# A change to a kernel

A Trainium2 kernel in raw Bass. Each change is traced through the code before it is run; then its result is given, and at the end why.

## The inputs

The reference program's inputs, by name, type and shape:

~~~text
x: float32 [8, 256, 128]
ctx_1024: float32 [8, 1601, 128]
itok_BxSx64_0_2047: int32 [8, 256, 64]
L0_xattn_Wq: float32 [128, 128]
L0_xattn_bq: float32 [128]
L0_xattn_Wkv: float32 [128, 256]
L0_xattn_bkv: float32 [256]
L0_xattn_Wo: float32 [128, 128]
L0_xattn_bo: float32 [128]
L0_ffn_w1: float32 [8, 352, 128]
L0_ffn_w2: float32 [8, 128, 352]
L0_ffn_w3: float32 [8, 352, 128]
L0_ffn_new_w1: float32 [1, 352, 128]
L0_ffn_new_w2: float32 [1, 128, 352]
L0_ffn_new_w3: float32 [1, 352, 128]
L0_ffn_gate_weight: float32 [8, 128]
L0_ffn_new_gate_weight: float32 [1, 128]
L0_ffn_gate_bias: float32 [1]
L1_xattn_W_q: float32 [128, 128]
L1_xattn_W_kv_down: float32 [128, 128]
L1_xattn_W_kv_up: float32 [256, 128]
L1_xattn_W_out: float32 [128, 128]
L1_ffn_gate_w: float32 [8, 128]
L1_ffn_w_gate: float32 [8, 128, 176]
L1_ffn_w_up: float32 [8, 128, 176]
L1_ffn_w_down: float32 [8, 176, 128]
L1_ffn_sw_gate: float32 [128, 176]
L1_ffn_sw_up: float32 [128, 176]
L1_ffn_sw_down: float32 [176, 128]
L1_ffn_shared_gate_w: float32 [1, 128]
~~~

## The kernel

This version passes the check below. Parts that the changes do not touch are left out, as marked.

~~~python
import numpy as np
import concourse.bass as bass
from concourse import mybir
from contextlib import ExitStack
P = 128
NB, NQ, D = 8, 256, 128
NS = NQ // P
NK = 1601
NK1 = 256
NIDX = 64
H, HD = 16, 8
NP = H // 2
SLOT = 64
KC = (NK + P - 1) // P
KLAST = NK - (KC - 1) * P
# ... lines 16 to 24 left out
NE = 9
I0, I1 = 352, 176
F0, F1 = NE * I0, NE * I1
NC0, NC1 = (F0 + P - 1) // P, (F1 + P - 1) // P
NEG = -1e30
CWP = 32
CWR = 2 * CWP + NE
NPS = 6
# ... lines 33 to 38 stand in the diff
def build(nc, x, ctx_in, itok, Wq, bq, Wkv, bkv, Wo, bo, w1, w2, w3, nw1, nw2, nw3, gw, ngw, gb,
          Wq1, Wd1, Wu1, Wout1, gw1, wg, wu, wd, swg, swu, swd, sgw, out):
    f32, bf16, i32, u32 = mybir.dt.float32, mybir.dt.bfloat16, mybir.dt.int32, mybir.dt.uint32
    ALU, ACT, AX = mybir.AluOpType, mybir.ActivationFunctionType, mybir.AxisListType.X
    k_parts = nc.dram_tensor("k_parts", [3, P, NK], bf16, kind="Internal").ap()
    k1_parts = nc.dram_tensor("k1_parts", [3, P, NK1], bf16, kind="Internal").ap()
    with ExitStack() as es:
        def sb(name, shape, dt=f32):
            return es.enter_context(nc.sbuf_tensor(name, shape, dt))
# ... lines 48 to 54 left out
        gb_bc = sb("gb_bc", [P, NE])
        gT = [sb("gT0", [P, NE]), sb("gT1", [P, NE])]
        gT_nat = [sb("g_nat0", [NE, P]), sb("g_nat1", [NE, P])]
        w1T, w3T, w2T = sb("w1T", [P, F0]), sb("w3T", [P, F0]), sb("w2T", [P, NC0, D])
        wg_sb, wu_sb, wd_sb = sb("wg_sb", [P, F1]), sb("wu_sb", [P, F1]), sb("wd_sb", [P, NC1, D])
        sel = [sb("sel0", [CWR, F0], bf16), sb("sel1", [CWR, F1], bf16)]
# ... lines 61 to 66 left out
        xn, xnT = sb("xn", [P, NS, D]), sb("xnT", [P, NQ])
        stats, mv = sb("stats", [P, NS, 6]), sb("mv", [P, NS, 2])
        veps, rstd, neg_half = (sb(n, [P, NS, 1]) for n in ("veps", "rstd", "neg_half"))
        big = sb("big", [P, 8192])
        onehot = big[:, :].bitcast(bf16).rearrange("p (q r) -> p q r", r=P)
        kf, kres = big[:, 0:NK], big[:, 1602:1602 + NK]
        kpart = [big[:, 3204 + 802 * t:3204 + 802 * (t + 1)].bitcast(bf16)[:, 0:NK] for t in range(3)]
        w1_nat = big[:, 0:NC0 * P].rearrange("p (c d) -> p c d", d=P)
        w3_nat = big[:, 4096:4096 + NC0 * P].rearrange("p (c d) -> p c d", d=P)
        kst = sb("kst", [P, NP, NK + 1], bf16)
        w2_nat = kst[:, :, :].rearrange("p a k -> p (a k)").bitcast(f32)[:, 0:F0]
        k1st = sb("k1st", [P, NP, NK1], bf16)
        vaug, v1aug = sb("vaug", [P, KC, H, V1]), sb("v1aug", [P, KC1, H, V1])
        ctx_sb, ctxT = sb("ctx_sb", [P, KC, D]), sb("ctxT", [P, NK])
        cT = sb("cT", [P, NK1])
        kpart1 = [sb(f"kpart1_{t}", [P, NK1], bf16)[:, :] for t in range(3)]
        qs, qres = sb("qs", [P, NS, H, HD]), sb("qres", [P, NS, H, HD])
# ... lines 84 to 90 stand in the diff
        kf1, kres1 = probs[:, 2, 0:NK1], probs[:, 2, NK1:2 * NK1]
        oT = sb("oT", [P, NQ])
        raw = sb("raw", [P, NS, H, V1])
        att, attT = sb("att", [P, NS, H, HD]), sb("attT", [P, NQ])
# ... lines 95 to 98 left out
        cntT = sb("cntT", [P, KC1, NQ])
        maskT, maskq = sb("maskT", [P, KC1, NQ], bf16), sb("maskq", [P, NS, NK1], bf16)
        lz, le, ls = sb("lz", [P, NS, NE]), sb("le", [P, NS, NE]), sb("ls", [P, NS, NE])
        lneg, lsum, lrec = sb("lneg", [P, NS]), sb("lsum", [P, NS]), sb("lrec", [P, NS])
        top, topi, topf = sb("top", [P, NS, 8]), sb("topi", [P, NS, 8], u32), sb("topf", [P, NS, 8])
        wden, wrec, wtop = sb("wden", [P, NS]), sb("wrec", [P, NS]), sb("wtop", [P, NS, 2])
# ... lines 105 to 111 stand in the diff
        ob = psum("ob", 512)
        quarter = [a0[:, 0:512], a0[:, 512:1024], a1[:, 0:512], a1[:, 512:1024]]
        gu_bank = quarter[0:3]
        cb_bank = bs[0:2]
# ... lines 116 to 121 left out
        def sem(name):
            s = es.enter_context(nc.semaphore(name))
            if first_sem[0] is None:
                first_sem[0] = s.num
            last_sem[0] = s.num
            return s
        last_sem = [None]
        ctx_in_s, x_in, idx_in, kst_in, k1st_in = (sem(n) for n in ("ctx_in", "x_in", "idx_in", "kst_in", "k1st_in"))
        kw_done, kw1_done = sem("kw_done"), sem("kw1_done")
# ... lines 131 to 137 stand in the diff
        mulv, mulp = sem("mulv"), sem("mulp")
        idxf_ready, idxT_psum, idxt_ready, qres_ready, onehot_ready, onehotv_ready, cnt_psum, cnt_ready, maskq_psum, maskq_ready = (
            sem(n) for n in ("idxf_ready", "idxT_psum", "idxt_ready", "qres_ready", "onehot_ready", "onehotv_ready", "cnt_psum", "cnt_ready", "maskq_psum", "maskq_ready"))
        gate_psum, lz_ready, le_ready, cwp_ready, cwT_psum, cwT_ready = (
            [sem(f"{n}{k}") for k in range(2)] for n in ("gate_psum", "lz_ready", "le_ready", "cwp_ready", "cwT_psum", "cwT_ready"))
        gu_ready, th_ready, gt_done, hu_done, cb_ready, hid_ready, down_done = (
            [sem(f"{n}{k}") for k in range(2)] for n in ("gu_ready", "th_ready", "gt_done", "hu_done", "cb_ready", "hid_ready", "down_done"))
        ctxT_psum, ctxT_ready, side_psum, side_act = (sem(n) for n in ("ctxT_psum", "ctxT_ready", "side_psum", "side_act"))
        side1_psum, side1_act = sem("side1_psum"), sem("side1_act")
        kp_ready, kres_ready, kp1_ready, kres1_ready = sem("kp_ready"), sem("kres_ready"), sem("kp1_ready"), sem("kres1_ready")
        dve_step, pool_step, act_step = sem("dve_step"), sem("pool_step"), sem("act_step")
        w_in, w2_in, stage_psum, stage_dve, stage_act, const_ready, pre_dve, kst_one, pre_bv, pre_psum, pre_bo, sel_zero, sel_part, sel_done = (
            sem(n) for n in ("w_in", "w2_in", "stage_psum", "stage_dve", "stage_act", "const_ready", "pre_dve", "kst_one", "pre_bv", "pre_psum", "pre_bo", "sel_zero", "sel_part", "sel_done"))
        xo_free = sem("xo_free")
        met = sem("met")
        round_sems = range(first_sem[0], last_sem[0] + 1)
        go = [sem(f"go{k}") for k in range(4)]
        out_stored = sem("out_stored")
# ... lines 156 to 159 left out
        class Steps:
# ... lines 161 to 167 left out
            def link(self, ins):
                self.do(ins)
                self.wait()
        block = es.enter_context(nc.Block())
        w1b = [(w1T, w1_nat), (w3T, w3_nat)]
        stages = []
        for dst, nat in w1b:
            for c in range(0, NC0, 4):
                src = [nat[0:rows(k, F0), k, :] for k in range(c, min(c + 4, NC0))]
                width = sum(rows(k, F0) for k in range(c, min(c + 4, NC0)))
                stages.append((dst[:, c * P:c * P + width], src))
        for c in range(0, NC0 - 1, 4):
            stages.append((w2T[:, c:c + 4, :].rearrange("p c d -> p (c d)"), [w2_nat[:, k * P:(k + 1) * P] for k in range(c, c + 4)]))
        stages.append((w2T[0:rows(NC0 - 1, F0), NC0 - 1, :], [w2_nat[:, (NC0 - 1) * P:F0]]))
# ... lines 182 to 187 left out
        def _(sp):
# ... lines 189 to 191 left out
            def load_ctx(b):
                sp.dma_start(ctx_sb[:, 0:KC - 1, :],
                             ctx_in[b, 0:(KC - 1) * P, :].rearrange("a (c p) d -> p (a c) d", p=P)).then_inc(ctx_in_s, 16)
                sp.dma_start(ctx_sb[0:KLAST, KC - 1, :],
                             ctx_in[b, (KC - 1) * P:NK, :].rearrange("a k d -> (a k) d")).then_inc(ctx_in_s, 16)
            def spread(parts, scratch, dst, done, filled, ready):
                for t in range(3):
                    sp.wait_ge(ready, t + 1)
                    sp.dma_start(scratch[t], parts[t]).then_inc(done, 16)
                    sp.wait_ge(done, 16 * (t + 1))
                    src = scratch[t].rearrange("(a h d) k -> h d a k", h=2, d=HD)
                    for hh in range(2):
                        for term in range(NT):
                            if KPART[term] == t:
                                r = SLOT * hh + HD * term
                                sp.dma_start(dst[r:r + HD, :, 0:src.shape[3]], src[hh]).then_inc(filled, 16)
# ... lines 208 to 238 left out
            sp.wait_ge(kst_one, 2)
            spread(kpart, k_parts, kst, kw_done, kst_in, kp_ready)
            spread(kpart1, k1_parts, k1st, kw1_done, k1st_in, kp1_ready)
# ... lines 242 to 254 left out
            with sp.Fori(0, NB) as i:
# ... lines 256 to 264 left out
                spread(kpart, k_parts, kst, kw_done, kst_in, kp_ready)
                sp.wait_ge(att_done, 2)
                spread(kpart1, k1_parts, k1st, kw1_done, k1st_in, kp1_ready)
                sp.wait_ge(x_ready, 4)
# ... lines 269 to 275 stand in the diff
        START, LEAD, LAG = 10, 12, 3
        fills0 = [("q", 0)]
        for x in range(NX):
            p, c = divmod(x, KC)
# ... lines 280 to 282 left out
            if c == Q_AT and p + 1 < NP:
                fills0.append(("q", p + 1))
        fills0.append(("c", NP - 1))
        fills1 = [("q", 0)]
        for p in range(NP):
            fills1 += [("e", 2 * p), ("e", 2 * p + 1)]
            if p + 1 < NP:
                fills1.append(("q", p + 1))
            if p >= 2:
                fills1.append(("c", p - 2))
# ... lines 293 to 298 stand in the diff
            return probs[:, x % NPS, :].rearrange("p (h q) -> p h q", h=2)
        @block.tensor
        def _(pe):
# ... lines 302 to 311 left out
            def all_queries(n, layer):
                pe.wait_ge(qst_ready, n)
                for half in range(2):
                    for k in range(8):
                        p, s = divmod(half * 8 + k, NS)
                        m = pe.transpose(all_bank[layer][half][:, k * P:(k + 1) * P],
                                         qst[:, s, 2 * p:2 * p + 2, :].rearrange("p h r -> p (h r)"), identb[:, :])
                    m.then_inc(all_psum, 1)
            def index_T():
                pe.wait_ge(idxf_ready, 1)
                pe.transpose(quarter[3][:, NQ:NQ + P], idx_f[:, :, :].rearrange("p s k -> p (s k)"), ident[:, :]).then_inc(idxT_psum, 1)
# ... lines 323 to 335 left out
            def attend_out(layer, w):
                pe.wait_ge(atT_ready, layer + 1)
# ... lines 338 to 356 stand in the diff
                for s in range(NS):
                    m = pe.matmul(bs[e % 3][:, s * 2 * V1:(s + 1) * 2 * V1], oT[:, s * P:(s + 1) * P], comb[:, :],
                                  start=True, stop=True)
                m.then_inc(b_rdy, 1)
            def scores(x):
                e = fill0["e", x]
                p, c = divmod(x, KC)
                kn = rows(c, NK)
# ... lines 365 to 368 left out
                pe.matmul(bs[e % 3][0:kn, :], kst[:, p, c * P:c * P + kn], qb[:, p % 2, :, :].rearrange("p h q -> p (h q)"),
                          start=True, stop=True).then_inc(b_ready, 1)
            def weigh(g):
                p, j = divmod(g, NG)
                last = min(2 * j + 1, KC - 1)
                pe.wait_ge(b_read, fill0["e", KC * p + last] + 1)
                if j == 0 and p >= 1:
                    pe.wait_ge(oT_ready, p)
                for c in range(2 * j, last + 1):
                    kn = rows(c, NK)
                    for hh in range(2):
                        q = QD * (2 * hh + c % 2)
                        m = pe.matmul(ob[q:q + V1, 0:NQ], vaug[0:kn, c, 2 * p + hh, :],
                                      probs[0:kn, (KC * p + c) % NPS, hh * NQ:(hh + 1) * NQ],
                                      start=(j == 0), stop=(c + 2 >= KC), skip_group_check=True, tile_position=(0, q))
# ... lines 384 to 394 stand in the diff
                        pair_queries(n, fill0[kind, n], m_ready, b_ready, b_read)
                    elif kind == "c":
                        if n == NP - 1:
                            for g in range(weighed[0], NP * NG):
                                weigh(g)
# ... lines 400 to 408 stand in the diff
                pe.drain().then_inc(att_done, 1)
            def context_T(g, read, n):
                if g == 0:
                    pe.wait_ge(ctx_in_s, 32)
                    pe.wait_ge(read, n)
                for c in range(4 * g, min(4 * g + 4, KC)):
                    kn = rows(c, NK)
                    m = pe.transpose(quarter[g][:, (c % 4) * P:(c % 4) * P + kn], ctx_sb[0:kn, c, :], ident[0:kn, 0:kn])
                m.then_inc(ctxT_psum, 1)
            def count(q0, q1):
                if q0 == 0:
                    pe.wait_ge(onehot_ready, NP)
                    pe.wait_ge(onehotv_ready, NP)
# ... lines 422 to 429 left out
            def mask_T():
                pe.wait_ge(x_ready, 2)
                for n in range(NS * KC1):
                    s, c = divmod(n, KC1)
                    m = pe.transpose(ob[:, :].bitcast(bf16)[:, n * P:(n + 1) * P], maskT[:, c, s * P:(s + 1) * P], identb[:, :])
                m.then_inc(maskq_psum, 1)
            def attention1():
                pe.wait_ge(maskq_ready, 1)
                pe.wait_ge(side_act, 8)
                def max_pair(p):
                    bank = (a0, a1)[p % 2]
# ... lines 441 to 444 left out
                    for hh in range(2):
                        o = SLOT * hh
                        cols = bank[:, hh * 512:(hh + 1) * 512].rearrange("p (s k) -> p s k", s=NS)
                        for s in range(NS):
                            pe.matmul(cols[:, s, :], identb[:, :], maskq[:, s, :], start=True, stop=False)
                            m = pe.matmul(cols[:, s, :], qa[o:o + SLOT, p, s, :], k1st[o:o + SLOT, p, :], start=False, stop=True)
# ... lines 451 to 475 left out
                for kind, n in fills1:
# ... lines 477 to 482 left out
                    elif kind == "e":
                        scores1(n)
                        if n % 2 == 1 and n // 2 + 3 < NP:
                            max_pair(n // 2 + 3)
                        if n == NX1 - 1:
                            weigh1(NP - 2)
                    else:
                        if n == NP - 1:
                            weigh1(NP - 1)
                        combine(n, fill1[kind, n], oT1_ready, b1_ready, b1_read)
                pe.drain().then_inc(att_done, 1)
            def next_keys(g):
# ... lines 495 to 498 left out
                n = min(MMAX, NK - g * MMAX)
                pe.matmul(side_bank[g % 2][:, 0:n], wkv_sb[:, 0:D], ctxT[:, g * MMAX:g * MMAX + n],
                          start=True, stop=True).then_inc(side_psum, 1)
            def next_values(g0, g1):
                for g in range(g0, g1):
                    pe.wait_ge(side_act, g + 3)
                    for c in range(4 * g, min(4 * g + 4, KC)):
                        kn = rows(c, NK)
# ... lines 507 to 512 left out
            def next_keys1():
                pe.wait_ge(side1_act, 1)
                pe.matmul(side_bank[1][:, 0:NK1], wu1T[:, 0:D], cT[:, :], start=True, stop=True).then_inc(side1_psum, 1)
                for c in range(KC1):
                    m = pe.matmul(side_bank[0][:, c * P:(c + 1) * P], cT[:, c * P:(c + 1) * P], wu1T[:, D:2 * D], start=True, stop=True)
# ... lines 518 to 524 stand in the diff
                m.then_inc(gate_psum[l], 1)
                if l == 0:
                    count(COUNT[3], P)
                def gate_up(c):
                    if c >= 3:
                        pe.wait_ge(hu_done[l], c - 2)
                    n = rows(c, ftot)
                    pe.matmul(gu_bank[c % 3][0:n, 0:NQ], wga[:, c * P:c * P + n], xnT[:, :], start=True, stop=True)
                    pe.matmul(gu_bank[c % 3][0:n, NQ:2 * NQ], wua[:, c * P:c * P + n], xnT[:, :], start=True, stop=True).then_inc(gu_ready[l], 1)
                def weights(c):
                    if c >= 2:
                        pe.wait_ge(hid_ready[l], c - 1)
                    n = rows(c, ftot)
                    pe.matmul(cb_bank[c % 2][0:n, 0:NQ], sel[l][:, c * P:c * P + n], cwT[:, :], start=True, stop=True).then_inc(cb_ready[l], 1)
                def down(c):
                    pe.wait_ge(hid_ready[l], c + 1)
                    n = rows(c, ftot)
                    for s in range(NS):
                        m = pe.matmul(ob[:, s * P:(s + 1) * P], hid[0:n, c % 4, s * P:(s + 1) * P], wda[0:n, c, :],
                                      start=(c == 0 and s == 0), stop=(c == nch - 1), skip_group_check=True)
                    m.then_inc(down_done[l], 1)
                if l == 0:
                    next_keys(0)
                else:
                    next_latent1()
# ... lines 550 to 581 stand in the diff
            for g, (dst, srcs) in enumerate(stages):
                if g >= 4:
                    pe.wait_ge((stage_dve, stage_act)[g % 2], (g - 4) // 2 + 1)
# ... lines 585 to 589 left out
                m.then_inc(stage_psum, 1)
            for k in range(2):
                pe.wait_ge((stage_dve, stage_act)[k], (len(stages) + 1 - k) // 2)
# ... lines 593 to 595 left out
            for g in range(4):
                context_T(g, stage_dve, 1)
# ... lines 598 to 631 left out
        def _(act):
            steps = Steps(act, act_step)
            def copy(o, i):
                return act.activation(o, i, ACT.Copy)
            def all_queries(n, layer):
                for half in range(2):
                    act.wait_ge(all_psum, n + half + 1)
                    copy(qa[:, 4 * half:4 * half + 4, :, :].rearrange("p a s q -> p (a s q)"), all_bank[layer][half]).then_inc(all_read, 1)
            def pair_queries(p, e, b_rdy, b_rd):
                act.wait_ge(b_rdy, e + 1)
                act.activation(qb[0:SLOT, p % 2, 0, :], bsb[e % 3][0:SLOT, 0:NQ], ACT.Copy)
                copy(qb[SLOT:P, p % 2, 1, :], bsb[e % 3][SLOT:P, 0:NQ]).then_inc(b_rd, 1)
            def evacuate(p, pv, o_rdy, count):
                act.wait_ge(pv, count)
                copy(oT[:, :], ob[:, 0:NQ]).then_inc(o_rdy, 1)
# ... lines 647 to 650 left out
            def attention0():
                for kind, n in fills0:
# ... lines 653 to 659 left out
                    else:
# ... lines 661 to 665 left out
                        act.activation(probs[0:kn, n % NPS, :], bs[e % 3][0:kn, :], ACT.Exp).then_inc(b_read, 1)
                        if c == O_AT and p >= 1:
                            evacuate(p - 1, pv_done, oT_ready, NG * p)
            def attention1():
                all_queries(0, 1)
                for kind, n in fills1:
# ... lines 672 to 678 left out
                    else:
# ... lines 680 to 682 left out
                        act.activation(probs[:, n % NPS, :], bs[e % 3][:, :], ACT.Exp).then_inc(b1_read, 1)
                        if n % 2 == 0 and n >= 4:
                            evacuate(n // 2 - 2, pv1_done, oT1_ready, n // 2 - 1)
            def next_keys(g):
                n = min(MMAX, NK - g * MMAX)
                act.wait_ge(side_psum, g + 1)
                act.activation(kf[:, g * MMAX:g * MMAX + n], side_bank[g % 2][:, 0:n], ACT.Identity,
                               bias=bk_col[:, 0:1]).then_inc(side_act, 1)
            def key_part(g):
                n = min(MMAX, NK - g * MMAX)
                act.wait_ge(side_act, g + 1)
                m = copy(kpart[0][:, g * MMAX:g * MMAX + n], kf[:, g * MMAX:g * MMAX + n])
                if g == 3:
                    m.then_inc(kp_ready, 1)
            def next_values():
                for g in range(4):
                    act.wait_ge(side_psum, g + 5)
                    nc_ = min(4, KC - 4 * g)
                    kn = rows(4 * g, NK)
                    copy(vaug[0:kn, 4 * g:4 * g + nc_, :, 0:HD],
                         side_bank[g % 2][0:kn, 0:nc_ * P].rearrange("p (c h d) -> p c h d", c=nc_, h=H)).then_inc(side_act, 1)
            def next_keys1():
                act.wait_ge(side1_psum, 1)
                copy(cT[:, :], side_bank[0][:, 0:NK1]).then_inc(side1_act, 1)
                act.wait_ge(side1_psum, 2)
                copy(kf1, side_bank[1][:, 0:NK1]).then_inc(side1_act, 1)
                act.wait_ge(side1_act, 2)
                copy(kpart1[0], kf1).then_inc(kp1_ready, 1)
                act.wait_ge(side1_psum, 3)
                copy(v1aug[:, :, :, 0:HD], side_bank[0][:, 0:NK1].rearrange("p (c h d) -> p c h d", c=KC1, h=H)).then_inc(side1_act, 1)
            def experts(l):
                nch, ftot = ((NC0, F0), (NC1, F1))[l]
                act.wait_ge(lz_ready[l], 1)
                act.activation(le[:, :, :], lz[:, :, :], ACT.Exp).then_inc(le_ready[l], 1)
# ... lines 717 to 720 left out
                for c in range(nch):
# ... lines 722 to 724 left out
                        act.wait_ge(gt_done[l], c - 2)
                    act.activation(th[0:n, c % 3, :], gu_bank[c % 3][0:n, 0:NQ], ACT.Tanh, scale=0.5).then_inc(th_ready[l], 1)
                    if l == 0 and 4 <= c < 7:
# ... lines 728 to 742 stand in the diff
                next_keys(g)
            for g in range(4):
                key_part(g)
# ... lines 746 to 759 left out
        def _(dve):
            def norm_stats(src, st):
# ... lines 762 to 767 left out
                dve.tensor_scalar(veps[:, :, :], mv[:, :, 1:2], EPS, None, ALU.add).then_inc(mv_ready, 1)
            def norm_apply(n, src):
                dve.wait_ge(rstd_ready, n)
                for s in range(NS):
                    m = dve.tensor_scalar(xn[:, s, :], src[:, s, :], mv[:, s, 0:1], rstd[:, s, :], ALU.subtract, ALU.mult)
                m.then_inc(ln_ready, 1)
            def norm_T(n, dst, last):
                dve.wait_ge(xT_psum, n)
                if last:
                    dve.wait_ge(idxT_psum, 1)
                    dve.tensor_copy(idx_t[:, :], quarter[3][:, NQ:NQ + P]).then_inc(idxt_ready, 1)
                dve.tensor_copy(dst, norm_bank[not last][:, 0:NQ]).then_inc(xT_ready, 1)
# ... lines 780 to 787 left out
            def scale_queries(n, layer, st):
                st.do(dve.memset(qst[:, :, :, KROWS:MROWS], 0.0))
                dve.wait_ge(q_psum, n)
                if layer == 0:
                    st.link(dve.scalar_tensor_tensor(out=qs[:, :, :, :].rearrange("p s h d -> p s (h d)"),
                                                     in0=q_bank[0][:, 0:NQ].rearrange("p (s n) -> p s n", s=NS), scalar=SCALE,
                                                     in1=bqs[:, :].unsqueeze(1).to_broadcast([P, NS, D]),
                                                     op0=ALU.mult, op1=ALU.add))
                else:
                    st.link(dve.tensor_scalar(qs[:, :, :, :], q_bank[1][:, 0:NQ].rearrange("p (s h d) -> p s h d", s=NS, h=H),
                                              SCALE, None, ALU.mult))
            def high_parts(st):
                st.link(dve.tensor_copy(qst[:, :, :, 0:8], qs[:, :, :, :]))
                return dve.tensor_tensor(qres[:, :, :, :], qs[:, :, :, :], qst[:, :, :, 0:8], ALU.subtract)
            def low_parts(st):
                st.link(dve.tensor_copy(qst[:, :, :, 8:16], qres[:, :, :, :]))
# ... lines 804 to 806 left out
            def attend_out(layer, xin, xout, st):
                dve.wait_ge((b_read, b1_read)[layer], (len(fills0), len(fills1))[layer])
                st.link(dve.reciprocal(rec[:, :, :], raw[:, :, :, HD]))
                dve.tensor_tensor(att[:, :, :, :], raw[:, :, :, 0:HD], rec[:, :, :].unsqueeze(3).to_broadcast([P, NS, H, HD]),
                                  ALU.mult).then_inc(at_ready, 1)
                dve.wait_ge(atT_psum, layer + 1)
                dve.tensor_copy(attT[:, :], quarter[0][:, 0:NQ]).then_inc(atT_ready, 1)
                dve.wait_ge(o_psum, layer + 1)
                dve.tensor_tensor(xout[:, :, :], quarter[2][:, 0:NQ].rearrange("p (s d) -> p s d", s=NS), xin[:, :, :],
                                  ALU.add).then_inc(x_ready, 1)
# ... lines 817 to 842 stand in the diff
                    if p < NP:
                        dve.wait_ge(pair_ready, p + 1)
                        dve.tensor_reduce(mx1[:, p, :, :].rearrange("p h s -> p (h s)"), (a0, a1)[p % 2][:, :].rearrange("p (n k) -> p n k", k=NK1),
                                          AX, ALU.max, negate=True).then_inc(pair_read, 1)
                    if p >= 2:
                        x = KC1 * (p - 2)
# ... lines 849 to 868 stand in the diff
                    st.link(dve.tensor_scalar(lz[:, :, 8:9], le[:, :, 8:9], 1.0, None, ALU.add))
                n = (NE, 8)[l]
                for s in range(NS):
                    st.do(dve.max(top[:, s, :], ls[:, s, 0:n]))
                st.wait()
                for s in range(NS):
                    st.do(dve.max_index(topi[:, s, :], top[:, s, :], ls[:, s, 0:n]))
                st.do(dve.tensor_tensor(wden[:, :], top[:, :, 0], top[:, :, 1], ALU.add))
                st.wait()
                if l == 0:
                    st.link(dve.tensor_scalar(wden[:, :], wden[:, :], 1e-20, None, ALU.add))
# ... lines 880 to 885 stand in the diff
                st.wait()
                st.do(dve.tensor_tensor(cwr[:, :, 0:n], cw[:, :, 0:n], cw2[:, :, 0:n], ALU.add))
                if l == 1:
                    st.do(dve.reciprocal(cwr[:, :, 8:9], lz[:, :, 8:9]))
                st.wait()
                st.link(dve.tensor_scalar(cw[:, :, :], cwr[:, :, :], 0.5, None, ALU.mult))
                st.link(dve.tensor_copy(cwp[:, :, 0:NE], cw[:, :, :]))
                st.link(dve.tensor_tensor(cwr[:, :, :], cw[:, :, :], cwp[:, :, 0:NE], ALU.subtract))
                st.link(dve.tensor_copy(cwp[:, :, CWP:CWP + NE], cwr[:, :, :]))
                dve.tensor_tensor(cwp[:, :, 2 * CWP:2 * CWP + NE], cwr[:, :, :], cwp[:, :, CWP:CWP + NE], ALU.subtract).then_inc(cwp_ready[l], 1)
            def next_context():
                for g in range(4):
                    n = min(MMAX, NK - g * MMAX)
                    dve.wait_ge(ctxT_psum, g + 1)
                    dve.tensor_copy(ctxT[:, g * MMAX:g * MMAX + n], quarter[g][:, 0:n]).then_inc(ctxT_ready, 1)
            def take_counts(st):
                dve.wait_ge(cnt_psum, 1)
                for s in range(NS):
                    st.do(dve.tensor_copy(cntT[:, :, s * P:(s + 1) * P].rearrange("p c q -> p q c"),
                                          cnt_bank[s][:, 0:P * KC1].rearrange("p (q c) -> p q c", c=KC1)))
                st.wait()
# ... lines 907 to 946 stand in the diff
                if l == 1:
                    dve.wait_ge(xo_free, 1)
                dve.tensor_tensor(xout[:, :, :], ob[:, 0:NQ].rearrange("p (s d) -> p s d", s=NS), xin[:, :, :], ALU.add).then_inc(x_ready, 1)
                dve.wait_ge(x_ready, 2 * l + 2)
            st = Steps(dve, dve_step)
            for l in range(2):
                dve.memset(sel[l][:, :], 0.0).then_inc(sel_zero, 1)
            for g, (dst, srcs) in enumerate(stages):
                if g % 2 == 0:
# ... lines 956 to 964 stand in the diff
            dve.memset(qst[:, :, :, :], 0.0).then_inc(pre_dve, 1)
            dve.memset(cwp[:, :, :], 0.0).then_inc(pre_dve, 1)
# ... lines 967 to 972 left out
            st.do(dve.tensor_scalar(bqs[:, :], bqs[:, :], SCALE, None, ALU.mult))
            next_context()
            dve.wait_ge(pre_psum, 1)
            dve.tensor_tensor(bo_bc[:, :], bs[0][:, 0:D], bo_bc[:, :], ALU.add).then_inc(pre_bo, 1)
            dve.wait_ge(x_in, 16)
# ... lines 978 to 983 stand in the diff
            with dve.Fori(0, NB):
                st = Steps(dve, dve_step)
# ... lines 986 to 992 left out
                st.link(high_parts(st))
# ... lines 994 to 1000 left out
        def _(pool):
# ... lines 1002 to 1004 left out
            def next_x():
# ... lines 1006 to 1008 left out
                st.link(pool.tensor_tensor(x0b[:, :, :], xs[0][:, :, :], bo_bc[:, :].unsqueeze(1).to_broadcast([P, NS, D]), ALU.add))
            def next_indices():
                pool.wait_ge(idxt_ready, 1)
                st.link(pool.tensor_scalar(idx_hi[:, :], idx_t[:, :], float(P), None, ALU.is_ge))
                st.link(pool.tensor_copy(idx_c[:, :, 1], idx_hi[:, :]))
                st.link(pool.tensor_scalar(idx_c[:, :, 0], idx_t[:, :], float(P), None, ALU.is_lt))
                st.link(pool.tensor_scalar(idx_hi[:, :], idx_hi[:, :], float(P), None, ALU.mult))
                st.link(pool.tensor_tensor(idx_lo[:, :], idx_t[:, :], idx_hi[:, :], ALU.subtract))
            def low_parts():
                pool.wait_ge(qres_ready, 1)
                st.link(pool.tensor_copy(qst[:, :, :, 8:16], qres[:, :, :, :]))
                st.link(pool.tensor_tensor(qst[:, :, :, 16:24], qres[:, :, :, :], qst[:, :, :, 8:16], ALU.subtract))
                st.link(pool.tensor_copy(qst[:, :, :, 24:40], qst[:, :, :, 0:16]))
                pool.tensor_copy(qst[:, :, :, 40:48], qst[:, :, :, 0:8]).then_inc(qst_ready, 1)
            def max_parts(src, p, ready, st):
                def col(t):
                    return qst[:, :, 2 * p:2 * p + 2, KROWS + t]
                st.link(pool.tensor_copy(col(0), src))
                st.link(pool.tensor_tensor(nmr[:, :, :], src, col(0), ALU.subtract))
                st.link(pool.tensor_copy(col(1), nmr[:, :, :]))
                pool.tensor_tensor(col(2), nmr[:, :, :], col(1), ALU.subtract).then_inc(ready, 1)
                pool.wait_ge(ready, p + 1)
            def attention0(st):
                for p in range(NP):
                    pool.wait_ge(nm_ready, p + 1)
# ... lines 1034 to 1037 left out
            def attention1(st):
                for p in range(NP + 1):
# ... lines 1040 to 1042 left out
                    if p >= 1:
                        x = KC1 * (p - 1) + 1
                        pool.wait_ge(b1_read, fill1["e", x] + 1)
                        pool.tensor_tensor(pair_rows(x), pair_rows(x), cntT[:, 1, :].unsqueeze(1).to_broadcast([P, 2, NQ]),
                                           ALU.mult).then_inc(mulp, 1)
            def split(src, res, parts, ready, res_ready):
                pool.wait_ge(ready, 1)
                pool.tensor_tensor(res, src, parts[0], ALU.subtract).then_inc(res_ready, 1)
                pool.wait_ge(res_ready, 1)
                pool.tensor_copy(parts[1], res).then_inc(ready, 1)
                pool.wait_ge(ready, 2)
                pool.tensor_tensor(parts[2], res, parts[1], ALU.subtract).then_inc(ready, 1)
# ... lines 1055 to 1075 left out
            for l, width, ftot in ((0, I0, F0), (1, I1, F1)):
# ... lines 1077 to 1081 left out
                pool.affine_select(out=part, in_=part, compare_op=ALU.is_ge, fill=0.0, base=width - 1,
                                   pattern=[[-1, ftot]], channel_multiplier=width).then_inc(sel_part, 1)
                pool.wait_ge(sel_part, l + 1)
# ... lines 1085 to 1125 left out
~~~

## The check

Each version is built for the chip and then run in the instruction-level simulator with its race detector on. The run must end, and the outputs must be finite and agree with the reference within bounds. A version can fail by a data race, a semaphore race, a deadlock, NaN or inf, wrong values, a read of memory that it has not written, or a refusal by the build. The simulator fills memory that was never written with NaN and refuses most reads of bytes that still belong to an earlier tile.

## Change 1, to the kernel above

~~~diff
--- before.py
+++ after.py
@@ -33,6 +33,7 @@
 NHV = 6
 QD = 32
 TWO_ONES = float(np.array([1.0, 1.0], np.float32).view(np.uint16)[1::2].copy().view(np.float32)[0])
+NM = 4
 MMAX = 512
 def rows(c, total):
     return min(P, total - c * P)
@@ -84,7 +85,7 @@
         qst = sb("qst", [P, NS, H, SLOT], bf16)
         qa = sb("qa", [P, NP, NS, P], bf16)
         qb = sb("qb", [P, 2, 2, NQ], bf16)
-        mx = sb("mx", [P, 2, NS, 2, 2])
+        mx = sb("mx", [P, 2, NS, 2, NM])
         mx1 = sb("mx1", [P, NP, 2, NS])
         nm, nmr = sb("nm", [P, 2, NS, 2]), sb("nmr", [P, NS, 2])
         probs = sb("probs", [P, NPS, 512])
@@ -105,7 +106,8 @@
         cw, cw2, cwr = sb("cw", [P, NS, NE]), sb("cw2", [P, NS, NE]), sb("cwr", [P, NS, NE])
         cwp = sb("cwp", [P, NS, CWR], bf16)
         cwT = sb("cwT", [CWR, NQ], bf16)
-        th, gt, hu = (big[:, 5632 + 768 * k:5632 + 768 * (k + 1)].rearrange("p (n q) -> p n q", q=NQ) for k in range(3))
+        th, gt = (big[:, 5632 + 768 * k:5632 + 768 * (k + 1)].rearrange("p (n q) -> p n q", q=NQ) for k in range(2))
+        hu = probs[:, 3:6, :].rearrange("p a (b q) -> p (a b) q", b=2)
         hid = probs[:, 0:2, :].rearrange("p a (b q) -> p (a b) q", b=2)
         a0, a1 = psum("a0", 1024), psum("a1", 1024)
         bs = [psum(f"b{k}", 512) for k in range(3)]
@@ -131,7 +133,7 @@
         mv_ready, rstd_ready, ln_ready, xT_psum, xT_ready = (sem(n) for n in ("mv_ready", "rstd_ready", "ln_ready", "xT_psum", "xT_ready"))
         q_psum, qst_ready, all_psum, all_read = (sem(n) for n in ("q_psum", "qst_ready", "all_psum", "all_read"))
         at_ready, atT_psum, atT_ready, o_psum, x_ready = (sem(n) for n in ("at_ready", "atT_psum", "atT_ready", "o_psum", "x_ready"))
-        half_ready, half_read, nm_ready, m_ready = sem("half_ready"), sem("half_read"), sem("nm_ready"), sem("m_ready")
+        part_ready, part_read, nm_ready, m_ready = sem("part_ready"), sem("part_read"), sem("nm_ready"), sem("m_ready")
         b_ready, b_read, pv_done, oT_ready, att_done = (sem(n) for n in ("b_ready", "b_read", "pv_done", "oT_ready", "att_done"))
         pair_ready, pair_read, m1_ready = sem("pair_ready"), sem("pair_read"), sem("m1_ready")
         b1_ready, b1_read, pv1_done, oT1_ready = (sem(n) for n in ("b1_ready", "b1_read", "pv1_done", "oT1_ready"))
@@ -269,7 +271,8 @@
                 sp.dma_start(out[bass.ds(i, 1)].rearrange("a (s p) d -> p (a s) d", p=P), xs[4][:, :, :]).then_inc(out_stored, 16)
                 close()
             sp.wait_ge(out_stored, 16)
-        NH0 = NP * 2 * NS * 2
+        NH0 = NP * NS * NM
+        PARTS = NS * NM
         NG = (KC + 1) // 2
         NX, NX1 = NP * KC, NP * KC1
         Q_AT, O_AT, C_AT = KC - 3, 1, 5
@@ -293,6 +296,8 @@
         fills1 += [("c", NP - 2), ("c", NP - 1)]
         COUNT = (20, 36, 96, 108)
         fill0, fill1 = ({f: n for n, f in enumerate(fills)} for fills in (fills0, fills1))
+        def weighted(c):
+            return max(0, min(c, 2 * (c - 3) + 1))
         def group(x):
             return NG * (x // KC) + x % KC // 2
         def pair_rows(x):
@@ -338,19 +343,17 @@
                 for s in range(NS):
                     m = pe.matmul(quarter[2][:, s * P:(s + 1) * P], attT[:, s * P:(s + 1) * P], w, start=True, stop=True)
                 m.then_inc(o_psum, 1)
-            def max_half(k):
-                u, half = divmod(k, 2)
-                p, r = divmod(u, 4)
-                hh, s = divmod(r, 2)
-                o = SLOT * hh
+            def max_part(k):
+                u, j = divmod(k, NM)
+                p, s = divmod(u, NS)
                 if k >= 2:
-                    pe.wait_ge(half_read, k - 1)
-                bank = (a0, a1)[half]
-                for k0 in range(0, 1024, MMAX):
-                    n = min(MMAX, NK - half * 1024 - k0)
-                    m = pe.matmul(bank[:, k0:k0 + n], qa[o:o + SLOT, p, s, :],
-                                  kst[o:o + SLOT, p, half * 1024 + k0:half * 1024 + k0 + n], start=True, stop=True)
-                m.then_inc(half_ready, 1)
+                    pe.wait_ge(part_read, k - 1)
+                n = min(MMAX, NK - j * MMAX)
+                for hh in range(2):
+                    o = SLOT * hh
+                    m = pe.matmul((a0, a1)[k % 2][:, hh * MMAX:hh * MMAX + n], qa[o:o + SLOT, p, s, :],
+                                  kst[o:o + SLOT, p, j * MMAX:j * MMAX + n], start=True, stop=True)
+                m.then_inc(part_ready, 1)
             def combine(p, e, o_rdy, b_rdy, b_rd):
                 pe.wait_ge(o_rdy, p + 1)
                 pe.wait_ge(b_rd, e - 2)
@@ -384,11 +387,11 @@
                 m.then_inc(pv_done, 1)
             def attention0():
                 done = [0]
-                def halves(upto):
+                def parts(upto):
                     while done[0] < min(upto, NH0):
-                        max_half(done[0])
+                        max_part(done[0])
                         done[0] += 1
-                halves(START)
+                parts(START)
                 weighed = [0]
                 for kind, n in fills0:
                     if kind == "q":
@@ -400,9 +403,9 @@
                         combine(n, fill0[kind, n], oT_ready, b_ready, b_read)
                     else:
                         scores(n)
-                        halves(min(START + (n + 1) * (8 + LEAD - START) // KC, LEAD + (n + 1) * 8 // KC))
+                        parts(min(START + (n + 1) * (PARTS + LEAD - START) // KC, LEAD + (n + 1) * PARTS // KC))
                         if KC * (NP - 1) + 4 <= n < KC * (NP - 1) + 8:
-                            context_T(n - KC * (NP - 1) - 4, half_read, NH0)
+                            context_T(n - KC * (NP - 1) - 4, part_read, NH0)
                         if n >= LAG and group(n - LAG + 1) > group(n - LAG):
                             weigh(weighed[0])
                             weighed[0] += 1
@@ -518,7 +521,6 @@
                 m.then_inc(side1_psum, 1)
             def experts(l):
                 wga, wua, wda, nch, ftot = ((w1T, w3T, w2T, NC0, F0), (wg_sb, wu_sb, wd_sb, NC1, F1))[l]
-                lag = 3
                 pe.wait_ge(xT_ready, 2 * l + 1)
                 for s in range(NS):
                     m = pe.matmul(bs[0][:, s * NE:(s + 1) * NE], xnT[:, s * P:(s + 1) * P], gT[l][:, :], start=True, stop=True)
@@ -550,32 +552,31 @@
                 gate_up(0)
                 if l == 1:
                     next_keys1()
-                gate_up(1)
-                gate_up(2)
+                for c in range(1, 4):
+                    gate_up(c)
                 pe.wait_ge(cwp_ready[l], 1)
                 for s in range(NS):
                     m = pe.transpose(bsb[0][0:CWR, s * P:(s + 1) * P], cwp[:, s, :], identb[:, :])
                 m.then_inc(cwT_psum[l], 1)
                 pe.wait_ge(cwT_ready[l], 1)
-                weights(0)
                 if l == 0:
                     pe.wait_ge(cnt_ready, 1)
-                weights(1)
-                for c in range(3, nch + lag):
+                for c in range(4, nch + 3):
                     if c < nch:
                         gate_up(c)
-                    if 2 <= c - 1 < nch:
-                        weights(c - 1)
-                    down(c - lag)
+                    for k in range(min(weighted(c - 1), nch), min(weighted(c), nch)):
+                        weights(k)
+                    for k in range(min(weighted(c - 3), nch), min(weighted(c - 2), nch)):
+                        down(k)
                     if l == 0 and 4 <= c < 7:
                         next_keys(c - 3)
-                    if l == 1 and c == 6:
+                    if l == 1 and c == 7:
                         pe.wait_ge(side1_act, 3)
                         norm_T(4, True)
                         index_T()
-                    if l == 1 and c == 8:
+                    if l == 1 and c == 9:
                         project(4, attT, wq_sb[:, :], True)
-                    if l == 1 and c == 14:
+                    if l == 1 and c == nch + 2:
                         all_queries(2, 0)
             pe.wait_ge(const_ready, 2)
             pe.wait_ge(w_in, 16 * 16)
@@ -728,15 +729,15 @@
                         next_keys(c - 3)
                     if l == 0 and 5 <= c < 9:
                         key_part(c - 5)
+            for l in range(2):
+                act.wait_ge(sel_part, l + 1)
+                for t in (1, 2):
+                    copy(sel[l][CWP * t:CWP * t + NE, :], sel[l][0:NE, :]).then_inc(sel_done, 1)
             for g, (dst, srcs) in enumerate(stages):
                 if g % 2 == 1:
                     act.wait_ge(stage_psum, g + 1)
                     np_, w = dst.shape
                     copy(dst, quarter[g % 4][0:np_, 0:w]).then_inc(stage_act, 1)
-            for l in range(2):
-                act.wait_ge(sel_part, l + 1)
-                for t in (1, 2):
-                    copy(sel[l][CWP * t:CWP * t + NE, :], sel[l][0:NE, :]).then_inc(sel_done, 1)
             act.wait_ge(w2_in, 16 * 15)
             act.wait_ge(stage_psum, len(stages))
             for g in range(4):
@@ -817,26 +818,26 @@
                 dve.wait_ge(x_ready, 2 * layer + 1)
             def attention0():
                 def join(p):
-                    dve.wait_ge(half_read, 8 * (p + 1))
+                    dve.wait_ge(part_read, PARTS * (p + 1))
                     if p >= 2:
                         dve.wait_ge(m_ready, p - 1)
-                    dve.tensor_tensor(nm[:, p % 2, :, :], mx[:, p % 2, :, :, 0], mx[:, p % 2, :, :, 1], ALU.min).then_inc(nm_ready, 1)
+                    dve.tensor_reduce(nm[:, p % 2, :, :].rearrange("p s h -> p (s h)"), mx[:, p % 2, :, :, :].rearrange("p s h j -> p (s h) j"),
+                                      AX, ALU.min).then_inc(nm_ready, 1)
                 for k in range(NH0):
-                    u, half = divmod(k, 2)
-                    p, r = divmod(u, 4)
-                    hh, s = divmod(r, 2)
-                    dve.wait_ge(half_ready, k + 1)
-                    if k % 8 == 0 and p >= 2:
+                    u, j = divmod(k, NM)
+                    p, s = divmod(u, NS)
+                    dve.wait_ge(part_ready, k + 1)
+                    if k % PARTS == 0 and p >= 2:
                         dve.wait_ge(nm_ready, p - 1)
-                    n = min(1024, NK - half * 1024)
-                    dve.tensor_reduce(mx[:, p % 2, s, hh, half:half + 1], (a0, a1)[half][:, 0:n], AX, ALU.max,
-                                      negate=True).then_inc(half_read, 1)
-                    if k % 8 == 7:
+                    n = min(MMAX, NK - j * MMAX)
+                    dve.tensor_reduce(mx[:, p % 2, s, :, j], (a0, a1)[k % 2][:, :].rearrange("p (h k) -> p h k", h=2)[:, :, 0:n], AX, ALU.max,
+                                      negate=True).then_inc(part_read, 1)
+                    if k % PARTS == PARTS - 1:
                         join(p)
-                    if k % 8 < NHV:
-                        q = 16 * p + k % 8
+                    if k % PARTS < NHV:
+                        q = 16 * p + k % PARTS
                         m = dve.tensor_scalar(onehot[:, q, :], iotab[:, :], idx_lo[:, q:q + 1], None, ALU.is_equal)
-                        if k % 8 == NHV - 1:
+                        if k % PARTS == NHV - 1:
                             m.then_inc(onehotv_ready, 1)
             def attention1(st):
                 for p in range(NP + 2):
@@ -849,20 +850,22 @@
                         dve.wait_ge(b1_read, fill1["e", x] + 1)
                         dve.tensor_tensor(pair_rows(x), pair_rows(x), cntT[:, 0, :].unsqueeze(1).to_broadcast([P, 2, NQ]),
                                           ALU.mult).then_inc(mulv, 1)
-            def routing(l, st):
+            def gate_logits(l, st):
                 dve.wait_ge(gate_psum[l], 1)
                 g = bs[0][:, 0:NS * NE].rearrange("p (s e) -> p s e", s=NS)
                 if l == 0:
                     st.link(dve.tensor_tensor(ls[:, :, :], g, gb_bc[:, :].unsqueeze(1).to_broadcast([P, NS, NE]), ALU.add))
                     dve.tensor_scalar(lz[:, :, :], ls[:, :, :], -1.0, None, ALU.mult).then_inc(lz_ready[l], 1)
-                    dve.wait_ge(le_ready[l], 1)
-                    st.link(dve.tensor_scalar(lz[:, :, :], le[:, :, :], 1.0, None, ALU.add))
-                    st.link(dve.reciprocal(ls[:, :, :], lz[:, :, :]))
                 else:
                     st.link(dve.tensor_reduce(lneg[:, :], g[:, :, 0:8], AX, ALU.max, negate=True))
                     dve.tensor_tensor(lz[:, :, 0:8], g[:, :, 0:8], lneg[:, :].unsqueeze(2).to_broadcast([P, NS, 8]), ALU.add)
                     dve.tensor_scalar(lz[:, :, 8:9], g[:, :, 8:9], -1.0, None, ALU.mult).then_inc(lz_ready[l], 1)
-                    dve.wait_ge(le_ready[l], 1)
+            def top_two(l, st):
+                dve.wait_ge(le_ready[l], 1)
+                if l == 0:
+                    st.link(dve.tensor_scalar(lz[:, :, :], le[:, :, :], 1.0, None, ALU.add))
+                    st.link(dve.reciprocal(ls[:, :, :], lz[:, :, :]))
+                else:
                     st.link(dve.tensor_reduce(lsum[:, :], le[:, :, 0:8], AX, ALU.add))
                     st.link(dve.reciprocal(lrec[:, :], lsum[:, :]))
                     st.link(dve.tensor_tensor(ls[:, :, 0:8], le[:, :, 0:8], lrec[:, :].unsqueeze(2).to_broadcast([P, NS, 8]), ALU.mult))
@@ -880,6 +883,8 @@
                 st.do(dve.tensor_copy(topf[:, :, :], topi[:, :, :]))
                 st.link(dve.reciprocal(wrec[:, :], wden[:, :]))
                 st.link(dve.tensor_tensor(wtop[:, :, :], top[:, :, 0:2], wrec[:, :].unsqueeze(2).to_broadcast([P, NS, 2]), ALU.mult))
+            def combine_weights(l, st):
+                n = (NE, 8)[l]
                 for s in range(NS):
                     st.do(dve.tensor_scalar(cw[:, s, 0:n], iota_f[:, 0:n], topf[:, s, 0:1], wtop[:, s, 0:1], ALU.is_equal, ALU.mult))
                     st.do(dve.tensor_scalar(cw2[:, s, 0:n], iota_f[:, 0:n], topf[:, s, 1:2], wtop[:, s, 1:2], ALU.is_equal, ALU.mult))
@@ -907,40 +912,44 @@
                 dve.tensor_scalar(maskT[:, :, :], cntT[:, :, :], 0.0, NEG, ALU.is_equal, ALU.mult).then_inc(cnt_ready, 1)
             def experts(l, xin, xout, st):
                 nch, ftot = ((NC0, F0), (NC1, F1))[l]
-                routing(l, st)
-                if l == 0:
-                    take_counts(st)
+                gate_logits(l, st)
                 def hidden(c):
                     n = rows(c, ftot)
                     dve.wait_ge(hu_done[l], c + 1)
                     dve.wait_ge(cb_ready[l], c + 1)
                     if c >= 4:
                         dve.wait_ge(down_done[l], c - 3)
-                    dve.tensor_tensor(hid[0:n, c % 4, :], hu[0:n, c % 3, :], cb_bank[c % 2][0:n, 0:NQ], ALU.mult).then_inc(hid_ready[l], 1)
+                    dve.tensor_tensor(hid[0:n, c % 4, :], hu[0:n, c % 6, :], cb_bank[c % 2][0:n, 0:NQ], ALU.mult).then_inc(hid_ready[l], 1)
                 for c in range(nch):
                     n = rows(c, ftot)
                     g = gu_bank[c % 3]
                     dve.wait_ge(th_ready[l], c + 1)
                     dve.scalar_tensor_tensor(out=gt[0:n, c % 3, :], in0=th[0:n, c % 3, :], scalar=1.0, in1=g[0:n, 0:NQ],
                                              op0=ALU.add, op1=ALU.mult).then_inc(gt_done[l], 1)
-                    if c == 0:
+                    if c == 3:
                         dve.wait_ge(cwT_psum[l], 1)
                         dve.tensor_copy(cwT[:, :], bsb[0][0:CWR, 0:NQ]).then_inc(cwT_ready[l], 1)
-                    if c >= 1:
-                        hidden(c - 1)
+                    for k in range(weighted(c - 1), weighted(c)):
+                        hidden(k)
                     dve.wait_ge(gt_done[l], c + 1)
-                    dve.tensor_tensor(hu[0:n, c % 3, :], gt[0:n, c % 3, :], g[0:n, NQ:2 * NQ], ALU.mult).then_inc(hu_done[l], 1)
+                    dve.tensor_tensor(hu[0:n, c % 6, :], gt[0:n, c % 3, :], g[0:n, NQ:2 * NQ], ALU.mult).then_inc(hu_done[l], 1)
+                    if c == 0:
+                        top_two(l, st)
+                    if c == 1:
+                        combine_weights(l, st)
+                    if c == 2 and l == 0:
+                        take_counts(st)
                     if l == 1:
-                        if c == 1:
+                        if c == 4:
                             dve.wait_ge(x_in, 16)
                             norm_stats(xs[0], st)
-                        if c == 3:
+                        if c == 5:
                             norm_apply(4, xs[0])
-                        if c == 5:
+                        if c == 7:
                             norm_T(4, attT[:, :], True)
-                        if c == 8:
+                        if c == 9:
                             scale_queries(2, 0, st)
-                        if c == 9:
+                        if c == 10:
                             high_parts(st).then_inc(qres_ready, 1)
                 hidden(nch - 1)
                 dve.wait_ge(down_done[l], nch)
@@ -956,9 +965,6 @@
                     dve.wait_ge(stage_psum, g + 1)
                     np_, w = dst.shape
                     dve.tensor_copy(dst, quarter[g % 4][0:np_, 0:w]).then_inc(stage_dve, 1)
-            dve.wait_ge(stage_psum, len(stages))
-            dve.memset(kst[:, :, :].rearrange("p a k -> p (a k)").bitcast(f32), TWO_ONES).then_inc(kst_one, 1)
-            dve.memset(k1st[:, :, :].rearrange("p a k -> p (a k)").bitcast(f32), TWO_ONES).then_inc(kst_one, 1)
             dve.memset(gb_bc[:, 0:8], 0.0).then_inc(pre_dve, 1)
             dve.memset(vaug[:, :, :, HD:V1], 1.0).then_inc(pre_dve, 1)
             dve.memset(v1aug[:, :, :, HD:V1], 1.0).then_inc(pre_dve, 1)
@@ -978,6 +984,9 @@
             norm_stats(xs[0], st)
             norm_apply(1, xs[0])
             norm_T(1, attT[:, :], True)
+            dve.wait_ge(stage_psum, len(stages))
+            dve.memset(kst[:, :, :].rearrange("p a k -> p (a k)").bitcast(f32), TWO_ONES).then_inc(kst_one, 1)
+            dve.memset(k1st[:, :, :].rearrange("p a k -> p (a k)").bitcast(f32), TWO_ONES).then_inc(kst_one, 1)
             scale_queries(1, 0, st)
             high_parts(st).then_inc(qres_ready, 1)
             meet(dve, 2)
~~~

### Trace

1. Hunks in order.
 - NM = 4; `mx` grows from 2 to 4 columns per (s, hh).
 - `hu` moves from `big` to `probs[:, 3:6, :]`, six slots of 256 columns.
 - `half_*` semaphores are renamed `part_*`.
 - NH0 = 64, PARTS = 8; `weighted(c)` is new.
 - `max_half` becomes `max_part` on a0/a1, and `attention0` follows it.
 - `lag` is removed in the PE's `experts`.
 - The PE expert schedule changes: `gate_up` 1 to 3 come early, `weights` and `down` follow `weighted`, and the layer 1 side work moves.
 - ACT copies `sel` before the stages.
 - The DVE maxima and join are reworked.
 - `routing` splits into `gate_logits`, `top_two` and `combine_weights`.
 - The DVE `hidden` order and hu slots change, and `take_counts` moves to c = 2.
 - The kst/k1st memsets move after `norm_T(1, ...)`.

2. Maxima. NH0 = 8·2·4 = 64, the old 8·2·2·2. For k = 0, p = 0, s = 0, j = 0, bank a0: hh = 0 fills columns 0:512 and hh = 1 fills 512:1024, one 512-column bank each. For k = 3, j = 3, n = 1601 − 1536 = 65, bank a1. For k = 63, p = 7, s = 1, j = 3, bank a1. DVE reads `(a0, a1)[k % 2]` viewed as [P, 2, 512], cut to n, and writes `mx[:, p % 2, s, :, j]`, which is [P, 2]. PE waits `part_read >= k - 1` for the tile two back, so reuse is ordered. `join(p)` waits `part_read >= 8(p+1)` and reduces [P, 4, 4] to [P, 4] in s, h order, matching nm's shape. Every mx column is written once per p before the join. The reuse wait on `nm_ready >= p - 1` covers the buffer of p − 2. No fault here.

3. Supply of parts. At n = 95, `12 + 96*8//13` = 71, above 64, so all parts are issued before `context_T(0, part_read, 64)`. That wait can be met.

4. Prologue on ACT. Do the `sel` copies placed ahead of the stages block anything? They wait on `sel_part`, raised by the pool after the select. DVE's `sel_zero` memsets precede its own stage loop and wait on nothing, so no printed line makes the pool depend on an ACT stage. PE stage 5 waits on `stage_act`, which arrives after the copies. Pool lines 1055 to 1075 are left out.

5. Moved kst memset. The old order put it before `next_context`. SP waits `kst_one >= 2` before `spread`, so the memset still precedes the fills. Now DVE first waits `x_in`, `rstd_ready`, `xT_psum` and `idxT_psum`. Does SP load x and the indices before its `kst_one` wait? Lines 208 to 238 and 242 to 254 are left out, so this stays open as a risk. The w2 source aliasing kst is covered by the `stage_psum >= len(stages)` wait, which moved along with the memset.

6. hu in probs. Slots 3 to 5 hold 1536 columns, six by 256. hid uses probs slots 0 and 1, and kf1/kres1 use slot 2, so none overlap. In layer 0 the earlier readers are PE `weigh` matmuls, which precede `gate_up` in PE order; the Trainium skill's TensorE page says matmuls complete in program order, and `gu_ready` carries that through ACT's `th_ready` to DVE.

7. `weighted` by hand: c = 0, 1, 2 give 0; c = 3 gives min(3, 1) = 1; c = 4 gives min(4, 3) = 3; c = 5 gives 5; c = 6 gives 6; then c. DVE runs `hidden` for k in `range(weighted(c - 1), weighted(c))`: c = 3 runs hidden(0), c = 4 runs 1 and 2, c = 5 runs 3 and 4, c = 6 runs 5. At c = nch − 1 it reaches hidden(nch − 2), and the trailing call runs hidden(nch − 1). All nch are covered. hu slot 0 is reused at c = 6, after hidden(0) at c = 3.

8. Start of the experts, l = 0, nch = 25. PE issues gate_up(0) to gate_up(2). gate_up(3) waits `hu_done >= 1`, and DVE produces hu(0) at c = 0 without needing cwT. DVE then runs `top_two` (le_ready comes from ACT), at c = 1 `combine_weights`, which raises cwp_ready, and at c = 2 `take_counts`. PE transposes cwp into bs[0]. DVE at c = 3 gets th_ready 4 from gate_up(3) and copies cwT. PE passes `cwT_ready` and `cnt_ready`. No cycle so far.

9. Which `weights` does PE issue? `weights(0)` and `weights(1)` ahead of the loop are removed. The loop is `for c in range(4, nch + 3)` with `for k in range(min(weighted(c - 1), nch), min(weighted(c), nch))`. At c = 4 that is range(1, 3): weights(1), weights(2). At c = 5: weights(3), weights(4). At c = 6: weights(5). At c = 25: weights(24). At c = 26 and 27: none. Is weights(0) issued anywhere? It would need c = 3, where weighted goes from 0 to 1, and the loop begins at 4. No printed call supplies it, and the hunk is contiguous there. DVE does run hidden(0) at c = 3. Chunk 0 never gets its expert weights, and `cb_ready[0]` receives 24 increments rather than 25.

10. Does `down` suffer the same? Its range is weighted(c − 3) to weighted(c − 2). At c = 4 it is empty, at c = 5 it is range(0, 1), at c = 6 range(1, 3), and at c = 27 range(24, 25). down covers 0 to 24.

11. Following the short count. hidden(0) waits `cb_ready >= 1`, which weights(1) meets, and reads bs[0], where only older data lies: the bf16 transpose, plus whatever earlier matmuls left. That product is wrong. weights(2) waits `hid_ready >= 1` before overwriting bs[0], so this is ordered. hidden(1) waits 2, met by weights(2), and reads bs[1]. weights(3) waits `hid_ready >= 2`. hidden(2) waits 3, met by weights(3), and reads weights(2)'s bank, while weights(4) waits `hid_ready >= 3`. Each wait is met by the next chunk's increment, and no bank is written while it is read. Middle trip: hidden(12) waits 13, met by weights(13), which needed `hid_ready >= 12`, given by hidden(11).

12. The tail. weights(24) waits `hid_ready >= 23`, met by hidden(22), and brings cb_ready to 24. hidden(23) waits 24 and passes. `hidden(nch - 1)` = hidden(24) waits `cb_ready[l] >= 25`, which never comes. PE at c = 27 calls down(24), which waits `hid_ready >= 25`, raised only by hidden(24). DVE stands on cb_ready and PE on hid_ready, so `x_ready` for layer 0's experts is never raised and the rest waits too.

13. Might an earlier fault show first? bs[0] has been filled across its partitions by attention scores. The cwT transposes leave pairs of small bf16 weights which, read as fp32, are finite. hidden(0) therefore probably gives finite wrong numbers, and no output is compared before the stall.

14. Remaining places. Layer 1 has nch = 13 and the same missing weights(0), but it is never reached. Its side work, with norm_T at PE c = 7 and DVE c = 7, project at 9 and scale at 9, and all_queries at c = 15, keeps producers ahead of consumers as far as the printed lines show.

15. Weighing. The certain fault is the missing `weights(0)`, leaving `cb_ready` one short of hidden(24)'s wait in the first batch, on every schedule. The stale read at hidden(0) precedes it but is ordered and likely finite. The unseen SP load order could only add another hang. The forecast is a deadlock between DVE at hidden(24) and PE at down(24).

Verdict before the run: it deadlocks (chance of passing: 3 in 100).

### Result

The version deadlocked.

~~~text
DeadlockException: Deadlock detected!
simulate(): machine quiescent with 57 timeline(s) still parked — deadlock:
  core 0 I-1663: parked on SemWait { wait: SyncWait { sync_type: semaphore, id: 171, ant_name: Some("hid_ready0"), wait_mode: sem_ge_imm, wait_value: Some(25), wait_reg: None }, receive_overhead_ns: 29 }
  core 0 I-200: parked on SemWait { wait: SyncWait { sync_type: semaphore, id: 129, ant_name: Some("att_done"), wait_mode: sem_ge_imm, wait_value: Some(2), wait_reg: None }, receive_overhead_ns: 0 }
  core 0 I-2642: parked on SemWait { wait: SyncWait { sync_type: semaphore, id: 177, ant_name: Some("side_psum"), wait_mode: sem_ge_imm, wait_value: Some(5), wait_reg: None }, receive_overhead_ns: 8 }
[cut]
~~~

## Trying a fix

Steps 9 and 12 found this fault: `hid_ready0` at 25 is the wait of `down(24)`, whose increment only `hidden(24)` supplies. A repair has to issue `weights(0)`; directly after `cwT_ready` its operand exists and `bs[0]` is free. The cut message omits the DVE wait.

~~~diff
--- before.py
+++ after.py
@@ -560,4 +560,5 @@
                 m.then_inc(cwT_psum[l], 1)
                 pe.wait_ge(cwT_ready[l], 1)
+                weights(0)
                 if l == 0:
                     pe.wait_ge(cnt_ready, 1)
~~~

The calls now cover chunks 0 to 24 in layer 0 and 0 to 12 in layer 1, so `cb_ready` reaches 25 and 13, and each `hidden` reads its own bank. `weights(0)` waits for nothing more, and `weights(2)` still follows `hidden(0)`. Layer 1 and later batches have not run: their moved norm, projection and query work, or a race on `hu` in `probs`, could show a second fault. The printed order supports a pass. Chance of passing: 88 in 100.

The patched version passed the check.

The run confirms that issuing `weights(0)` ends the stall and that layer 1 and the later batches finish with accepted values and no reported race; the patched version was not run on a chip. The patch cures the fault at the PE, adds no wait and gives up nothing of the change. The one shared `experts` function serves both layers, so no other place needs mending. The moved hunks were tested together, so none is proven alone.

## Why change 1 failed

The rule comes from the code: `hidden(c)` waits `cb_ready[l] >= c + 1`, and each `weights` call gives one increment, so PE has to issue all `nch` chunks. Before the change, the explicit `weights(0)` and `weights(1)` stood ahead of a loop that went on from chunk 2.

A chip would be harmed: by the same semaphore arithmetic it would hang, and `hidden(0)` would already have multiplied by stale PSUM (not run). The Trainium skill's page on debugging hangs names unsatisfiable semaphore waits as a cause.

The trace in hindsight. The forecast was right. Steps 9 and 12 decided it, and they hold.

Step 5 rested on left-out SP lines. The result settles its doubt, since the run got past `kst_one` into the layer 0 experts, and the patched version passed with the same order. Step 4 also leaned on unseen pool lines and is settled the same way. Step 13's finite stale product was a guess that no message shows. The patched version does not have that stale read, because `weights(0)` fills the bank first. Step 14 on layer 1 was not reached in the failing run; the patched version covers it.

To carry over. When a software pipeline's prologue calls are replaced by a range over a schedule function, list the indices each stage issues from the loop's first trip to its last. Compare the count with the consumer's final semaphore wait, because a missing first item can surface only at the last one.
